# Sharing the restacking DMAs of the attention operands between the SP and Activation queues

A Trainium2 kernel in raw Bass, reviewed for correctness before it was run.

## The reference

~~~python
import numpy as np
import jax
import jax.numpy as jnp
def _softmax(x, axis=-1):
    return jax.nn.softmax(x, axis=axis)
def _gelu(x):
    return jax.nn.gelu(x, approximate=True)
def _silu(x):
    return jax.nn.silu(x)
def _sigmoid(x):
    return jax.nn.sigmoid(x)
def _layernorm(x, axis=-1, eps=1e-05):
    m = jnp.mean(x, axis=axis, keepdims=True)
    v = jnp.var(x, axis=axis, keepdims=True)
    return (x - m) / jnp.sqrt(v + eps)
def _scatter_add(tgt, idx, src, axis=0):
    return tgt.at[idx].add(src)
def _segment_sum(src, seg, n):
    return jax.ops.segment_sum(src, seg, n)
kernel_name = 'mk_lm_tower_d1_tok_ids1024_r4_fee1c9'
def setup_inputs(seed: int=0):
    np.random.seed(seed)
    _w = jnp.asarray
    def _rec_inputs():
        import jax
        import jax.numpy as jnp
        _rk = jax.random.key(seed)
        x = jax.random.randint(jax.random.fold_in(_rk, 1), (8, 256), 0, 31993, jnp.int32)
        return x
    x = _rec_inputs()
    def _L0_tok_setup():
        import jax, jax.numpy as jnp
        import numpy as np
        VOCAB_SIZE = 8000
        EMBED_DIM = 256
        def _trunc_normal(key, shape, lo=-3.0, hi=3.0):
            return jax.random.truncated_normal(key, lo, hi, shape, dtype=jnp.float32)
        key = jax.random.key(seed)
        k_x, k_w = jax.random.split(key)
        x = jax.random.randint(k_x, (4, 512), 0, VOCAB_SIZE, dtype=jnp.int64 if jax.config.read('jax_enable_x64') else jnp.int32)
        embeddings = _trunc_normal(k_w, (VOCAB_SIZE, EMBED_DIM))
        return {'x': x, 'embeddings': embeddings}
    _L0_tok_all = _L0_tok_setup()
    _L0_tok_in = {k: v for k, v in _L0_tok_all.items() if k in ('embeddings',)}
    del _L0_tok_all
    def _L0_attn_setup():
        import jax, jax.numpy as jnp
        import numpy as np
        N_HEADS = 16
        def _rotate_half(t):
            shp = t.shape
            t2 = t.reshape(*shp[:-1], shp[-1] // 2, 2)
            return jnp.stack((-t2[..., 1], t2[..., 0]), axis=-1).reshape(shp)
        key = jax.random.key(seed)
        k1, k2, k3 = jax.random.split(key, 3)
        B, N, D = (2, 512, 256)
        x = jax.random.normal(k1, (B, N, D), dtype=jnp.float32)
        w_qkv = jax.random.normal(k2, (D, 3 * D), dtype=jnp.float32) * D ** (-0.5)
        w_proj = jax.random.normal(k3, (D, D), dtype=jnp.float32) * D ** (-0.5)
        return {'x': x, 'w_qkv': w_qkv, 'w_proj': w_proj}
    _L0_attn_all = _L0_attn_setup()
    _L0_attn_in = {k: v for k, v in _L0_attn_all.items() if k in ('w_qkv', 'w_proj')}
    del _L0_attn_all
    def _L0_ffn_setup():
        import jax, jax.numpy as jnp
        import numpy as np
        B, S, H, E = (2, 2048, 256, 8)
        SCALE = 0.5
        key = jax.random.key(seed)
        k1, k2 = jax.random.split(key)
        x = jax.random.normal(k1, (B, S, H), dtype=jnp.float32)
        gate_w = jax.random.normal(k2, (E, H), dtype=jnp.float32) * 0.02
        coeff = SCALE * (1.0 + 0.05 * jnp.arange(E, dtype=jnp.float32))
        expert_w = coeff[:, None, None] * jnp.eye(H, dtype=jnp.float32)
        return {'x': x, 'gate_w': gate_w, 'expert_w': expert_w}
    _L0_ffn_all = _L0_ffn_setup()
    _L0_ffn_in = {k: v for k, v in _L0_ffn_all.items() if k in ('gate_w', 'expert_w')}
    del _L0_ffn_all
    return {'x': x, 'L0_tok_embeddings': _L0_tok_in['embeddings'], 'L0_attn_w_qkv': _L0_attn_in['w_qkv'], 'L0_attn_w_proj': _L0_attn_in['w_proj'], 'L0_ffn_gate_w': _L0_ffn_in['gate_w'], 'L0_ffn_expert_w': _L0_ffn_in['expert_w']}
def reference(x, L0_tok_embeddings, L0_attn_w_qkv, L0_attn_w_proj, L0_ffn_gate_w, L0_ffn_expert_w):
    import jax
    import jax.numpy as jnp
    def _L0_tok_ref(x, embeddings):
        import jax, jax.numpy as jnp
        import numpy as np
        VOCAB_SIZE = 8000
        EMBED_DIM = 256
        def _trunc_normal(key, shape, lo=-3.0, hi=3.0):
            return jax.random.truncated_normal(key, lo, hi, shape, dtype=jnp.float32)
        vocab_size = embeddings.shape[0]
        onehot = (x[..., None] == jnp.arange(vocab_size)).astype(embeddings.dtype)
        return jnp.einsum('...v,vd->...d', onehot, embeddings)
    def _L0_attn_ref(x, w_qkv, w_proj):
        import jax, jax.numpy as jnp
        import numpy as np
        N_HEADS = 16
        def _rotate_half(t):
            shp = t.shape
            t2 = t.reshape(*shp[:-1], shp[-1] // 2, 2)
            return jnp.stack((-t2[..., 1], t2[..., 0]), axis=-1).reshape(shp)
        B, N, D = x.shape
        H = N_HEADS
        hd = D // H
        qkv = x @ w_qkv
        qkv = qkv.reshape(B, N, 3, H, hd).transpose(2, 0, 3, 1, 4)
        q, k, v = (qkv[0], qkv[1], qkv[2])
        inv_freq = 1.0 / 10000.0 ** (jnp.arange(0, hd, 2, dtype=jnp.float32) / hd)
        freqs = jnp.arange(N, dtype=jnp.float32)[:, None] * inv_freq[None, :]
        sin = jnp.repeat(jnp.sin(freqs), 2, axis=-1)[None, None]
        cos = jnp.repeat(jnp.cos(freqs), 2, axis=-1)[None, None]
        q = q * cos + _rotate_half(q) * sin
        k = k * cos + _rotate_half(k) * sin
        scale = hd ** (-0.5)
        attn = jax.nn.softmax(jnp.einsum('bhqd,bhkd->bhqk', q, k) * scale, axis=-1)
        out = jnp.einsum('bhqk,bhkd->bhqd', attn, v)
        out = out.transpose(0, 2, 1, 3).reshape(B, N, D)
        return out @ w_proj
    def _L0_ffn_ref(x, gate_w, expert_w):
        import jax, jax.numpy as jnp
        import numpy as np
        B, S, H, E = (2, 2048, 256, 8)
        SCALE = 0.5
        scores = jnp.einsum('bsh,eh->bse', x, gate_w)
        chosen = jnp.argmax(scores, axis=-1)
        onehot = jax.nn.one_hot(chosen, gate_w.shape[0], dtype=x.dtype)
        expert_out = jnp.einsum('bsh,efh->bsef', x, expert_w)
        return x + jnp.einsum('bsef,bse->bsf', expert_out, onehot)
    h = _L0_tok_ref(x, L0_tok_embeddings)
    h = h + _L0_attn_ref(_layernorm(h, axis=-1), L0_attn_w_qkv, L0_attn_w_proj)
    h = h + _L0_ffn_ref(_layernorm(h, axis=-1), L0_ffn_gate_w, L0_ffn_expert_w)
    return h
_drawn_inputs = setup_inputs
def setup_inputs(seed=0):
    import zlib
    import numpy as np
    out = dict(_drawn_inputs(seed))
    spreads = {}
    factors = {}
    for name, (base, spread) in spreads.items():
        noise = np.random.default_rng([zlib.crc32(name.encode()), seed]).standard_normal(out[name].shape)
        drawn = base * np.exp(spread * noise) if base else spread * noise
        out[name] = jnp.asarray(drawn.astype(out[name].dtype))
    for name, factor in factors.items():
        out[name] = (out[name] * factor).astype(out[name].dtype)
    return out
~~~

## The kernel before

This version passed the check below.

Parts that the change does not touch are left out, as marked.

~~~python
from contextlib import ExitStack
import numpy as np
import concourse.bass as bass
from concourse import mybir
F32 = mybir.dt.float32
F32R = mybir.dt.float32r
I32 = mybir.dt.int32
U32 = mybir.dt.uint32
ALU = mybir.AluOpType
ACT = mybir.ActivationFunctionType
AX = mybir.AxisListType
P = 128
EPS = 1e-5
RING = 8
STRIP = 32
N_EXP = 8
STACKS = 3
VALS = 3
def rope_tables(n, hd):
    inv = (1.0 / np.float32(10000.0) ** (np.arange(0, hd, 2, dtype=np.float32) / np.float32(hd))).astype(np.float32)
    angle = np.arange(n, dtype=np.float32)[:, None] * inv[None, :]
    cos = np.repeat(np.cos(angle), 2, axis=-1)
    sin = np.repeat(np.sin(angle), 2, axis=-1)
    sin[:, 0::2] *= -1
    both = np.stack([cos, sin], axis=1).astype(np.float32)
    return np.ascontiguousarray(both.reshape(n // P, P, 2, hd).transpose(1, 0, 2, 3))
def tower(nc, x, emb, w_qkv, w_proj, gate_w, expert_w, rope, ramp, out):
    NB, N, _ = out.shape
    V, D = emb.shape
    HD = rope.shape[3]
    NH = D // HD
    NT = N // P
    C = D // P
    GROUPS = NH // 4
    SCALE = float(HD) ** -0.5
    KS = 3 * HD
    KM = KS + 2
    assert NT == 2 and C == 2 and NH == 16 and HD == 16 and NB % 2 == 0
    with ExitStack() as ctx:
        def sb(name, shape, dt=F32):
            return ctx.enter_context(nc.sbuf_tensor(name, shape, dt))
        def bank(name):
            return ctx.enter_context(nc.psum_tensor(name, [P, 512], F32))
        def sem(name):
            return ctx.enter_context(nc.semaphore(name))
        rope_sb = sb("rope_sb", [P, NT, 2, HD])
        ramp_sb = sb("ramp_sb", [P, N_EXP])
        ident = sb("ident", [P, P])
# ... lines 49 to 66 left out
        x_l = sb("x_l", [P, C, NT, P], F32R)
        rope_a = sb("rope_a", [P, NT, 2 * NH, HD])
        rope_b = sb("rope_b", [P, NT, 2 * NH, HD])
        qk = sb("qk", [P, NT, 4, HD, 8])
        parts = sb("parts", [P, 2, 4, N], F32R)
        Q_LOW, Q_HIGH, K_HIGH, K_LOW = range(4)
        with nc.sbuf_tensor("ew_raw", [P, C, N_EXP * D], F32) as ew_raw:
            pass
        late_stacks = sb("late_stacks", [P, 8, 2, N], F32R)
        stacks = [sb(f"stacks{i}", [P, 8, 2, N], F32R) for i in range(2)] + [late_stacks]
        vals = [sb(f"vals{i}", [P, NT, NH, STRIP]) for i in range(VALS)]
        neg_max = sb("neg_max", [P, 2, NT, 8])
        max_parts = sb("max_parts", [P, 2, NT, 2, 2, 4], F32R)
# ... lines 80 to 84 left out
        o_t = sb("o_t", [P, GROUPS, N])
        o_rs = sb("o_rs", [P, NT, NH])
        o_n = sb("o_n", [P, NT, NH, HD])
        o_h = sb("o_h", [P, C, NT, P], F32R)
        o_l = sb("o_l", [P, C, NT, P], F32R)
# ... lines 90 to 105 left out
        def pair_of_banks(name):
            return ctx.enter_context(nc.psum_tensor(name, [P, 2, 512], F32))
# ... lines 108 to 118 left out
        h_zero, filled, pool_filled, ident_ok, identr_ok = map(sem, "h_zero filled pool_filled ident_ok identr_ok".split())
        wqkv_h_ok, wqkv_l_ok, wp_h_ok, wp_l_ok = map(sem, "wqkv_h_ok wqkv_l_ok wp_h_ok wp_l_ok".split())
        ew_h_ok, ew_l_ok, gw_h_ok, gw_l_ok = map(sem, "ew_h_ok ew_l_ok gw_h_ok gw_l_ok".split())
        f_stats, f_moments, f_var, f_rstd, f_normed = map(sem, "f_stats f_moments f_var f_rstd f_normed".split())
        xt_ps, xh_ok, xl_ok, v_ps, v_ok, qk_ps = map(sem, "xt_ps xh_ok xl_ok v_ps v_ok qk_ps".split())
        roped, rotated, qkt_ps, qkh_ok, qkl_ok, ones_ok = map(
            sem, "roped rotated qkt_ps qkh_ok qkl_ok ones_ok".split())
        ones_in = sem("ones_in")
        stack_in = sem("stack_in")
        s_ps, max_ok, mh_ok, ml_ok, mt_ps, mt_ok = map(sem, "s_ps max_ok mh_ok ml_ok mt_ps mt_ok".split())
        m_in = [sem("m_in0"), sem("m_in1")]
        t_ps, exp_ok, o_ps, o_ok = map(sem, "t_ps exp_ok o_ps o_ok".split())
        ot_ps, ors_ok, on_ok, ont_ps, oh_ok, ol_ok, proj_ps, h1_ok = map(
            sem, "ot_ps ors_ok on_ok ont_ps oh_ok ol_ok proj_ps h1_ok".split())
        g_stats, g_moments, g_var, g_rstd, g_normed, base_ok = map(
            sem, "g_stats g_moments g_var g_rstd g_normed base_ok".split())
        yt_ps, yh_ok, yl_ok, gate_ps, gate_ok, gatet_ps, score_ok, top_ok, at_ok, mask_ok = map(
            sem, "yt_ps yh_ok yl_ok gate_ps gate_ok gatet_ps score_ok top_ok at_ok mask_ok".split())
        exp_ps, acc_ok, res_ok, out_ok = map(sem, "expert_ps acc_ok res_ok out_ok".split())
        SLOTS = 16
        VISITS = 8
        UNITS = 8
        FRONT = dict(stats=-8, norm=-6, x=-5, x_low=-4, qk0=-3, qk1=-1, rotate0=-2, rotate1=0, t0=1, low0=2, t1=3, low1=4, v=5)
        EARLY = dict(stats=-8, norm=-6, x=-5, x_low=-4, qk0=-3, qk1=-2, rotate0=-2, rotate1=-1, t0=0, low0=1, t1=1, low1=2, v=3)
        SECOND = dict(stats=-13, norm=-13, x=-12, x_low=-11, qk0=-10, qk1=-9, rotate0=-9, rotate1=-8, t0=-6, low0=-5, t1=-5,
                      low1=-4, v=-3)
        POST = dict(o0=2, o1=4, norm0=3, norm1=5, on=6, o_low=7, proj=8, residual=9, stats=10, g_norm=11,
                    y=12, y_low=13, gate=14, gate_t=15, choose=15)
        LAST = dict(o0=2, o1=2, norm0=3, norm1=3, on=4, o_low=5, proj=6, residual=7, stats=7, g_norm=8,
                    y=9, y_low=10, gate=11, gate_t=12, choose=12)
        def early(k):
            return k < 4
        def front(k, what):
            table = SECOND if k == 1 else EARLY if early(k) else FRONT
            return SLOTS * (k - 2) + table[what]
        def post(k, what):
            return SLOTS * (k + 1) + (LAST if last(k) else POST)[what]
        def batches(when, what, g):
            return [k for k in range(NB) if when(k, what) == g]
        def here(b, k):
            return 0 <= b + k < NB
        def steps(step):
            for b in range(-3, NB + 2):
                step(b, b % 2)
        def front_bank(k, t):
            return e_bank if early(k) and t == 1 else f_bank
        def first(b):
            return b == -2
        def second(b):
            return b == -1
        def score_pair(b, v):
            return t_pair if b == 0 and v % 2 else s_pair
        def maxima_slot(b):
            return 9 if b < 3 else 11
        def place(h):
            return 64 * (h % 2), h // 2
        def head(h):
            return 8 * (h % 2) + h // 2
        def expert_banks(b):
            return [e_bank, f_bank] + s_bank if b >= NB - 3 else [e_bank]
        def unit_in(b, s):
            slots = (0, 1, 2, 3, 5, 7, 8, 10) if b == NB else (1, 3, 5, 7, 9, 11, 13, 14) if b == NB - 1 else tuple(range(0, NH, 2))
            return slots.index(s) if s in slots else None
        def last(b):
            return b == NB - 1
        def strips_bank(b, t):
            return t_bank[0] if last(b) and t == 1 else m_bank
        def wait(engine, semaphore, value):
            if value > 0:
                engine.wait_ge(semaphore, value)
        block = ctx.enter_context(nc.Block())
        @block.sync
        def _(sp):
            sp.sem_inc(out_ok, 16)
            sp.dma_start(ids[:, :], x).then_inc(ids_in, 16)
            for c in range(C):
                sp.dma_start(wqkv_raw[:, c, :], w_qkv[c * P:(c + 1) * P, :]).then_inc(wqkv_in[c], 16)
            sp.dma_start(rope_sb[:, :, :, :], rope).then_inc(rope_in, 16)
            sp.dma_start(ramp_sb[:, :], ramp).then_inc(rope_in, 16)
            sp.dma_start(gw_raw[:, :, :], gate_w).then_inc(gw_in, 16)
            for b in range(2):
                sp.wait_ge(gathered[b], 16 * NT)
            sp.dma_start(wp_raw, w_proj.rearrange("(c p) n -> p c n", p=P)).then_inc(wp_in, 16)
            sp.dma_start(ew_raw[:, :, :], expert_w).then_inc(ew_in, 16)
            def maximum(b, u):
                wait(sp, mt_ok, b * 2 + u + 1)
                for half in range(2):
                    r = 64 * half + KS
                    sp.dma_start(stacks[b % STACKS][r:r + 2, 4 * u:4 * u + 4, 0, :].bitcast(F32),
                                 max_rows[8 * half:8 * half + 8, u, :].bitcast(F32)).then_inc(m_in[u], 16)
            def restack(b):
                wait(sp, qkl_ok, b * NT + NT)
                wait(sp, t_ps, (b - STACKS) * NH + NH)
                for half in range(2):
                    r = 64 * half
                    both = stacks[b % STACKS][r:r + HD, :, :, :].bitcast(F32)
                    sp.dma_start(both.rearrange("d j k n -> d j (k n)"),
                                 parts[:, half, Q_HIGH:K_HIGH + 1, :].bitcast(F32)).then_inc(stack_in, 16)
                    for i, (q_part, k_part) in enumerate(((Q_LOW, K_HIGH), (Q_HIGH, K_LOW))):
                        for k, part in enumerate((q_part, k_part)):
                            at = r + (i + 1) * HD
                            sp.dma_start(stacks[b % STACKS][at:at + HD, :, k, :].bitcast(F32),
                                         parts[:, half, part, :].bitcast(F32)).then_inc(stack_in, 16)
            def store(b):
                wait(sp, res_ok, b + 2)
                sp.dma_start(out[b].rearrange("(t p) d -> p t d", p=P), res[:, :, :]).then_inc(out_ok, 16)
            def step(b, p):
                if here(b, 0):
                    maximum(b, 1)
                if b == 0:
                    sp.wait_ge(ew_l_ok, 8)
                    ones_rows(2)
                if here(b, 2):
                    restack(b + 2)
                if here(b, 1):
                    maximum(b + 1, 0)
                if here(b, -2):
                    store(b - 2)
            sp.wait_ge(ones_ok, 1)
            def ones_rows(i):
                for half in range(2):
                    r = 64 * half + KS
                    sp.dma_start(stacks[i][r:r + 2, :, 1, :].bitcast(F32), ones[:, :]).then_inc(ones_in, 16)
            for i in range(2):
                ones_rows(i)
            steps(step)
            sp.wait_ge(out_ok, 16 * (NB + 1))
        @block.gpsimd
        def _(pool):
            g = nc.gpsimd
            pool.sem_inc(res_ok, 1)
            g.memset(ident[:, :], 0.0).then_inc(pool_filled, 1)
            g.memset(neg_half[:, :], -0.5).then_inc(pool_filled, 1)
            pool.wait_ge(pool_filled, 2)
            g.affine_select(out=ident[:, :], in_=ident[:, :], compare_op=ALU.not_equal, fill=1.0, base=0,
                            pattern=[[-1, P]], channel_multiplier=1).then_inc(ident_ok, 1)
            pool.wait_ge(ids_in, 16)
            def gather(b):
                for j in range(b * NT, (b + 1) * NT):
                    pool.wait_ge(h_zero, b + 1)
                    g.indirect_dma_start(h0[:, j, :], None, emb, bass.IndirectOffsetOnAxis(ap=ids[:, j:j + 1], axis=0),
                                         bounds_check=V - 1, oob_is_err=False).then_inc(gathered[b], 16)
            def f_rs_of(b):
                wait(pool, f_moments, b * NT + NT)
                g.tensor_scalar(f_ve[:, :], f_mv[:, :, 1], EPS, None, ALU.add).then_inc(f_var, 1)
                wait(pool, f_var, b + 1)
                g.tensor_tensor(f_rs[:, :], f_ve[:, :], neg_half[:, :], ALU.pow).then_inc(f_rstd, 1)
            def rotated_sum(b, t):
                wait(pool, roped, b * 2 * NT + 2 * t + 2)
                g.tensor_tensor(qk[:, t, :, :, :].rearrange("p g d j -> p g j d"),
                                rope_a[:, t, :, :].rearrange("p (g j) d -> p g j d", j=8),
                                rope_b[:, t, :, :].rearrange("p (g j) d -> p g j d", j=8),
                                ALU.add).then_inc(rotated, 1)
            def g_rs_of(b):
                wait(pool, g_moments, b * NT + NT)
                g.tensor_scalar(g_ve[:, :], g_mv[:, :, 1], EPS, None, ALU.add).then_inc(g_var, 1)
                wait(pool, g_var, b + 1)
                g.tensor_tensor(g_rs[:, :], g_ve[:, :], neg_half[:, :], ALU.pow).then_inc(g_rstd, 1)
            def residuals(b):
                wait(pool, g_normed, b * NT + NT)
                g.tensor_tensor(base[:, :, :], h1[:, :, :], yn[:, :, :], ALU.add).then_inc(base_ok, 1)
            def finish(b):
                wait(pool, acc_ok, b * 16 + 17)
                wait(pool, out_ok, b * 16 + 16)
                g.tensor_tensor(res[:, :, :], acc[:, 0, :, :], acc[:, 1, :, :], ALU.add).then_inc(res_ok, 1)
            def expert_weights(ks):
                for k in ks:
                    pool.wait_ge(ew_h_ok, k + 1)
                    w = slice(k % 4 * 2 * D, (k % 4 + 1) * 2 * D)
                    g.tensor_tensor(ew_l[:, k // 4, w], ew_raw[:, k // 4, w], ew_h[:, k // 4, w].bitcast(F32),
                                    ALU.subtract).then_inc(ew_l_ok, 1)
            def gate_weights():
                pool.wait_ge(gw_h_ok, 1)
                g.tensor_tensor(gw_parts[:, :, 1, :], gw_raw[:, :, :], gw_parts[:, :, 0, :].bitcast(F32),
                                ALU.subtract).then_inc(gw_l_ok, 1)
            def step(b, p):
                for s in range(SLOTS):
                    g_at = SLOTS * b + s
                    for t in range(NT):
                        for k in batches(front, f"rotate{t}", g_at):
                            rotated_sum(k, t)
                    for k in batches(front, "stats", g_at):
                        f_rs_of(k)
                    for k in batches(post, "stats", g_at):
                        g_rs_of(k)
                    for k in batches(post, "g_norm", g_at):
                        residuals(k)
                    if s == 0 and here(b, -3):
                        finish(b - 3)
                    if s == 6 and b == -2:
                        gather(2)
                        gather(3)
                    if s == 6 and b in (-1, 0):
                        gather(2 * b + 6)
                        gather(2 * b + 7)
                    if s == 6 and b == -1:
                        gate_weights()
                    if s % 2 and b == -1:
                        expert_weights([s // 2])
                if b == NB + 1:
                    finish(b - 2)
            gather(0)
            gather(1)
            steps(step)
        @block.tensor
        def _(pe):
# ... lines 325 to 341 left out
            def project_v(b):
                wait(pe, qkl_ok, b * NT + NT)
                for t in range(NT):
                    m = product(f_bank[:, t * D:(t + 1) * D], lambda c: x_h[:, c, t, :], lambda c: x_l[:, c, t, :],
                                lambda c: wqkv_h[:, c, 2 * D:3 * D], lambda c: wqkv_l[:, c, 2 * D:3 * D])
                m.then_inc(v_ps, 1)
            def project_qk(b, t):
# ... lines 349 to 352 left out
                elif early(b):
                    wait(pe, qkl_ok, b * NT)
                else:
                    wait(pe, roped, b * 2 * NT + 2)
                product(front_bank(b, t)[:, :], lambda c: x_h[:, c, t, :], lambda c: x_l[:, c, t, :],
                        lambda c: wqkv_h[:, c, 0:2 * D], lambda c: wqkv_l[:, c, 0:2 * D]).then_inc(qk_ps, 1)
            def qk_transpose(b, t):
# ... lines 360 to 363 left out
                else:
                    wait(pe, qkh_ok, b * NT + 1)
                    wait(pe, qkl_ok, b * NT + 1)
                wait(pe, rotated, b * NT + t + 1)
                for i in range(4):
# ... lines 369 to 371 left out
            def scores_wait(b, v, half):
                if v == 0:
                    wait(pe, stack_in, b * 160 + 160)
                done = 2 * v - 2 if b == 0 else b * NH + 2 * v
                wait(pe, max_ok, done - half)
            def scores_tile(b, v, half, t):
                r, pair = place(2 * v + half)
                m = mm(score_pair(b, v)[:, half, t * N:(t + 1) * N], stacks[b % STACKS][r:r + KS, pair, 0, t * P:(t + 1) * P],
                       stacks[b % STACKS][r:r + KS, pair, 1, :], start=True, stop=True)
                if t == NT - 1:
                    m.then_inc(s_ps, 1)
# ... lines 383 to 389 left out
            def t_scores_wait(b, v, half):
                if v == 0 and b == 0:
                    pe.wait_ge(ones_in, 64)
                    pe.wait_ge(wp_l_ok, 1)
                    pe.wait_ge(gw_l_ok, 1)
                    pe.wait_ge(max_ok, NH)
                if v == 0 and b == 2:
                    pe.wait_ge(ones_in, 96)
                if v % 4 == 0:
                    wait(pe, m_in[v // 4], b * 32 + 32)
                wait(pe, exp_ok, b * NH + 2 * v + half - 1)
            def t_scores_tile(b, v, half, c):
                r, pair = place(2 * v + half)
                m = mm(t_pair[:, half, c * N:(c + 1) * N], stacks[b % STACKS][r:r + KM, pair, 1, c * P:(c + 1) * P],
                       stacks[b % STACKS][r:r + KM, pair, 0, :], start=True, stop=True)
                if c == NT - 1:
                    m.then_inc(t_ps, 1)
            def visit(b, v):
                for half in range(2):
# ... lines 409 to 424 left out
            def outputs(b, g):
                wait(pe, exp_ok, b * NH + 4 * g + 4)
                if g == 0 or g == 1 and maxima_slot(b + 1) == 9 or g == 2 and maxima_slot(b + 1) == 11:
                    outs_free(b, g)
# ... lines 429 to 445 left out
            def on_transpose(b):
                wait(pe, on_ok, b * NT + NT)
                for c in range(C):
                    for t in range(NT):
                        k = (c * NT + t) * P
                        m = tr(m_bank[:, k:k + P],
                               o_n[:, t, c * NH // C:(c + 1) * NH // C, :].rearrange("p h d -> p (h d)"), ident[:, :])
                m.then_inc(ont_ps, 1)
            def out_project(b):
# ... lines 455 to 466 left out
            def gate(b, p):
                wait(pe, yl_ok, b + 1)
                for c in range(C):
                    for part in (y_h[p], y_l[p]):
                        m = mm(m_bank[0:2 * N_EXP, 0:N], gw_parts[:, c, :, :].rearrange("p a e -> p (a e)"),
                               part[:, c, :, :].rearrange("p t n -> p (t n)"),
                               start=(c == 0 and part is y_h[p]), stop=(c == C - 1 and part is y_l[p]))
                m.then_inc(gate_ps, 1)
            def gate_transpose(b):
# ... lines 476 to 480 left out
            def experts(b, p, n, banks):
# ... lines 482 to 484 left out
                if b == NB - 3 and n == 1:
                    wait(pe, max_ok, NB * NH)
                same = b > NB - 3
                wait(pe, acc_ok, b * 16 + 2 * (n - len(banks) + 1 if same else max(n - len(banks) + 1, 0)) + 1)
                product(banks[n % len(banks)][:, :], lambda c: y_h[p][:, c, t, :], lambda c: y_l[p][:, c, t, :],
                        lambda c: ew_h[:, c, 2 * u * D:2 * (u + 1) * D],
                        lambda c: ew_l[:, c, 2 * u * D:2 * (u + 1) * D]).then_inc(exp_ps, 1)
            def step(b, p):
                for s in range(SLOTS):
                    g_at = SLOTS * b + s
                    if s % 2 == 0:
                        visit(b, s // 2)
                    if here(b, 0) and s == 3:
                        max_transpose(b, 1)
                    if here(b, 1) and s == maxima_slot(b + 1):
                        max_transpose(b + 1, 0)
                    for k in batches(post, "o1", g_at):
                        if not last(k):
                            o_transpose(k, 1)
                    for k in batches(post, "on", g_at):
                        on_transpose(k)
                    for k in batches(post, "proj", g_at):
                        if last(k):
                            out_project(k)
                    for k in batches(post, "y", g_at):
                        y_transpose(k)
                    for k in batches(post, "gate", g_at):
                        gate(k, k % 2)
                    for k in batches(post, "gate_t", g_at):
                        gate_transpose(k)
                    for k in batches(front, "x", g_at):
                        x_transpose(k)
                    for t in range(NT):
                        for k in batches(front, f"qk{t}", g_at):
                            project_qk(k, t)
                    for t in range(NT):
                        for k in batches(front, f"t{t}", g_at):
                            qk_transpose(k, t)
                    for k in batches(front, "v", g_at):
                        project_v(k)
                    if here(b, -1) and s == 1:
                        outputs(b - 1, 3)
                    if here(b, 0) and s in (5, 9, 13):
                        outputs(b, (s - 5) // 4)
                    if here(b, -2) and unit_in(b, s) is not None:
                        experts(b - 2, p, unit_in(b, s), expert_banks(b - 2))
                    for k in batches(post, "o0", g_at):
                        o_transpose(k, 0)
                        if last(k):
                            o_transpose(k, 1)
                    for k in batches(post, "proj", g_at):
                        if not last(k):
                            out_project(k)
            pe.wait_ge(ident_ok, 1)
            pe.wait_ge(identr_ok, 1)
            pe.wait_ge(filled, VALS)
            steps(step)
        @block.scalar
        def _(act):
            def copy(o, i):
                return nc.scalar.activation(o, i, ACT.Copy)
            def x_high(b):
                wait(act, xt_ps, b + 1)
                copy(x_h[:, :, :, :].rearrange("p c t n -> p (c t n)"), f_bank[:, :]).then_inc(xh_ok, 1)
            def values(b):
                wait(act, v_ps, b + 1)
                copy(vals[b % VALS][:, :, :, 0:HD], f_bank[:, :].rearrange("p (t h d) -> p t h d", t=NT, h=NH)).then_inc(v_ok, 1)
            def qk_high(b, t):
                wait(act, qkt_ps, b * NT + t + 1)
                wait(act, stack_in, b * 160)
                copy(parts[:, :, Q_HIGH:K_HIGH + 1, t * P:(t + 1) * P].rearrange("p i k n -> p k i n"),
                     front_bank(b, t)[:, :].rearrange("p (k i n) -> p k i n", k=2, i=2)).then_inc(qkh_ok, 1)
            def max_row(b, u):
                wait(act, mt_ps, b * 2 + u + 1)
                copy(max_rows[:, u, :], o_bank[0:16, N:2 * N]).then_inc(mt_ok, 1)
            def exp(b, v):
                if v % 2 == 0:
                    wait(act, o_ps, b * GROUPS + v // 2 - 1)
                for half in range(2):
                    wait(act, t_ps, b * NH + 2 * v + half + 1)
                    nc.scalar.activation(probs[:, (2 * v + half) % RING, :, :].rearrange("p c n -> p (c n)"), t_pair[:, half, :],
                                         ACT.Exp, scale=SCALE).then_inc(exp_ok, 1)
            def outputs(b, g):
                wait(act, o_ps, b * GROUPS + g + 1)
                if g == 0:
                    wait(act, ot_ps, b * NT)
                copy(o_t[:, g, :], o_bank[:, 0:N]).then_inc(o_ok, 1)
            def o_high(b):
                wait(act, ont_ps, b + 1)
                copy(o_h[:, :, :, :].rearrange("p c t n -> p (c t n)"), m_bank[:, :]).then_inc(oh_ok, 1)
            def y_high(b, p):
                wait(act, yt_ps, b + 1)
                copy(y_h[p][:, :, :, :].rearrange("p c t n -> p (c t n)"), m_bank[:, :]).then_inc(yh_ok, 1)
            def gate_row(b):
                wait(act, gate_ps, b + 1)
                copy(gate_rows[:, :], m_bank[0:2 * N_EXP, 0:N]).then_inc(gate_ok, 1)
            def expert_weights(k):
                if k == 0:
                    act.wait_ge(ew_in, 16)
                w = slice(k % 4 * 2 * D, (k % 4 + 1) * 2 * D)
                copy(ew_h[:, k // 4, w], ew_raw[:, k // 4, w]).then_inc(ew_h_ok, 1)
            def step(b, p):
                for s in range(SLOTS):
                    g_at = SLOTS * b + s
                    if here(b, 0) and s % 2 == 0:
                        exp(b, s // 2)
                    if here(b, 0) and s == 3:
                        max_row(b, 1)
                    if here(b, -1) and s == 1:
                        outputs(b - 1, 3)
                    for k in batches(front, "x", g_at):
                        x_high(k)
                    if here(b, 0) and s in (6, 10, 14):
                        outputs(b, (s - 6) // 4)
                    for k in batches(post, "on", g_at):
                        o_high(k)
                    for t in range(NT):
                        for k in batches(front, f"t{t}", g_at):
                            qk_high(k, t)
                    for k in batches(front, "v", g_at):
                        values(k)
                    if here(b, 1) and s == maxima_slot(b + 1):
                        max_row(b + 1, 0)
                    for k in batches(post, "y", g_at):
                        y_high(k, k % 2)
                    for k in batches(post, "gate", g_at):
                        gate_row(k)
                    if second(b) and s % 2:
                        expert_weights(s // 2)
                    if first(b) and s == 4:
                        act.wait_ge(wp_in, 16)
                        copy(wp_h[:, :, :], wp_raw).then_inc(wp_h_ok, 1)
                        act.wait_ge(gw_in, 16)
                        copy(gw_parts[:, :, 0, :], gw_raw[:, :, :]).then_inc(gw_h_ok, 1)
            for c in range(C):
                act.wait_ge(wqkv_in[c], 16)
                copy(wqkv_h[:, c, :], wqkv_raw[:, c, :]).then_inc(wqkv_h_ok, 1)
            act.wait_ge(filled, VALS)
            steps(step)
        @block.vector
        def _(dve):
            v = nc.vector
            def norm_stats(b, src, st, mv, stats, moments):
                for t in range(NT):
                    v.bn_stats(st[:, t, :], src(t)).then_inc(stats, 1)
                for t in range(NT):
                    wait(dve, stats, b * NT + t + 1)
                    v.bn_aggr(mv[:, t, :], st[:, t, :]).then_inc(moments, 1)
            def f_norm_a(b):
                dve.wait_ge(gathered[b], 16 * NT)
                norm_stats(b, lambda t: h0[:, b * NT + t, :], f_st, f_mv, f_stats, f_moments)
            def f_norm_b(b):
                wait(dve, f_rstd, b + 1)
                for t in range(NT):
                    v.tensor_scalar(xn[:, t, :], h0[:, b * NT + t, :], f_mv[:, t, 0:1], f_rs[:, t:t + 1],
                                    ALU.subtract, ALU.mult).then_inc(f_normed, 1)
            def x_low(b):
                wait(dve, xh_ok, b + 1)
                v.tensor_tensor(x_l[:, :, :, :].rearrange("p c t n -> p (c t n)"), f_bank[:, :],
                                x_h[:, :, :, :].rearrange("p c t n -> p (c t n)").bitcast(F32),
                                ALU.subtract).then_inc(xl_ok, 1)
            def rotate(b, t):
                if t == 0 and b == 0:
                    dve.wait_ge(rope_in, 32)
                wait(dve, qk_ps, b * NT + t + 1)
                src = front_bank(b, t)[:, :].rearrange("p (h d) -> p h d", d=HD)
                cos = rope_sb[:, t, 0:1, :].broadcast_to([P, 2 * NH, HD])
                v.tensor_tensor(rope_a[:, t, :, :], src, cos, ALU.mult).then_inc(roped, 1)
                swap = front_bank(b, t)[:, :].rearrange("p (h i two) -> p h i two", two=2, i=HD // 2)[:, :, :, ::-1]
                sin = rope_sb[:, t, 1:2, :].broadcast_to([P, 2 * NH, HD]).rearrange("p h (i two) -> p h i two", two=2)
                v.tensor_tensor(rope_b[:, t, :, :].rearrange("p h (i two) -> p h i two", two=2), swap, sin,
                                ALU.mult).then_inc(roped, 1)
            def qk_low(b, t):
                wait(dve, qkh_ok, b * NT + t + 1)
                v.tensor_tensor(parts[:, :, Q_LOW:K_LOW + 1:K_LOW - Q_LOW, t * P:(t + 1) * P].rearrange("p i k n -> p k i n"),
                                front_bank(b, t)[:, :].rearrange("p (k i n) -> p k i n", k=2, i=2),
                                parts[:, :, Q_HIGH:K_HIGH + 1, t * P:(t + 1) * P].rearrange("p i k n -> p k i n").bitcast(F32),
                                ALU.subtract).then_inc(qkl_ok, 1)
            def maximum(b, k):
                for half in (1, 0):
                    wait(dve, s_ps, b * NH + 2 * k + 2 - half)
                    v.tensor_reduce(neg_max[:, k // 4, :, 4 * half + k % 4],
                                    score_pair(b, k)[:, half, :].rearrange("p (t n) -> p t n", t=NT), AX.X, ALU.max,
                                    negate=True).then_inc(max_ok, 1)
            def max_split(b, u):
                wait(dve, max_ok, b * NH + 8 * u + 8)
                whole = neg_max[:, u, :, :].rearrange("p t (i j) -> p t i j", i=2)
                v.tensor_copy(max_parts[:, u, :, :, 0, :], whole).then_inc(mh_ok, 1)
                wait(dve, mh_ok, b * 2 + u + 1)
                v.tensor_tensor(max_parts[:, u, :, :, 1, :], whole,
                                max_parts[:, u, :, :, 0, :].bitcast(F32), ALU.subtract).then_inc(ml_ok, 1)
            def o_norm(b, t):
                wait(dve, ot_ps, b * NT + t + 1)
                o = strips_bank(b, t)[:, :].rearrange("p (h s) -> p h s", s=STRIP)
                v.reciprocal(o_rs[:, t, :], o[:, :, HD]).then_inc(ors_ok, 1)
                wait(dve, ors_ok, b * NT + t + 1)
                v.tensor_tensor(o_n[:, t, :, :], o[:, :, 0:HD],
                                o_rs[:, t, :].rearrange("p (h o) -> p h o", o=1).broadcast_to([P, NH, HD]),
                                ALU.mult).then_inc(on_ok, 1)
            def o_low(b):
                wait(dve, oh_ok, b + 1)
                v.tensor_tensor(o_l[:, :, :, :].rearrange("p c t n -> p (c t n)"), m_bank[:, :],
                                o_h[:, :, :, :].rearrange("p c t n -> p (c t n)").bitcast(F32),
                                ALU.subtract).then_inc(ol_ok, 1)
            def residual(b):
                wait(dve, proj_ps, b + 1)
                for t in range(NT):
                    v.tensor_tensor(h1[:, t, :], m_bank[:, t * D:(t + 1) * D], h0[:, b * NT + t, :],
                                    ALU.add).then_inc(h1_ok, 1)
            def g_norm_a(b):
                wait(dve, h1_ok, b * NT + NT)
                norm_stats(b, lambda t: h1[:, t, :], g_st, g_mv, g_stats, g_moments)
# ... lines 697 to 706 left out
            def choose(b, p):
                wait(dve, gatet_ps, b + 1)
                both = m_bank[:, N:N + NT * 2 * N_EXP].rearrange("p (t a e) -> p t e a", t=NT, a=2)
                v.tensor_reduce(score[:, :, :], both, AX.X, ALU.add).then_inc(score_ok, 1)
                wait(dve, score_ok, b + 1)
                for t in range(NT):
# ... lines 713 to 797 left out
            for i in range(VALS):
                v.memset(vals[i][:, :, :, HD:STRIP], 0.0).then_inc(h_zero, 1)
            dve.wait_ge(h_zero, NB + VALS)
            for i in range(VALS):
                v.memset(vals[i][:, :, :, HD:HD + 1], 1.0).then_inc(filled, 1)
            steps(step)
def kernel(x, L0_tok_embeddings, L0_attn_w_qkv, L0_attn_w_proj, L0_ffn_gate_w, L0_ffn_expert_w):
# ... lines 805 to 821 left out
    args = [nc.dram_tensor(f"in_{n}", a.shape, mybir.dt.from_np(a.dtype), kind="ExternalInput").ap()
            for n, a in arrays.items()]
    out = nc.dram_tensor("out", (*x.shape, d), F32, kind="ExternalOutput").ap()
# ... lines 825 to 828 left out
~~~

## The change

For each batch, ten DMAs copy the high and low parts of the rotated Q and K from `parts` into the partition layout of `stacks`, and SP issued all of them. The change leaves the five for partitions 0 to 47 on SP as `restack_first` and moves the five for partitions 64 to 111 to the Activation queue as `restack_second`, called right after `values(k)`. Both halves count into `stack_in`, so a batch still adds 160 and the waits on PE and ACT stay as they were. The aim is to save issue time on SP, so that the score matmuls of the next batch can start sooner.

~~~diff
--- before.py
+++ after.py
@@ -205,21 +205,20 @@
                 for half in range(2):
                     r = 64 * half + KS
                     sp.dma_start(stacks[b % STACKS][r:r + 2, 4 * u:4 * u + 4, 0, :].bitcast(F32),
                                  max_rows[8 * half:8 * half + 8, u, :].bitcast(F32)).then_inc(m_in[u], 16)
-            def restack(b):
+            def restack_first(b):
                 wait(sp, qkl_ok, b * NT + NT)
                 wait(sp, t_ps, (b - STACKS) * NH + NH)
-                for half in range(2):
-                    r = 64 * half
-                    both = stacks[b % STACKS][r:r + HD, :, :, :].bitcast(F32)
-                    sp.dma_start(both.rearrange("d j k n -> d j (k n)"),
-                                 parts[:, half, Q_HIGH:K_HIGH + 1, :].bitcast(F32)).then_inc(stack_in, 16)
-                    for i, (q_part, k_part) in enumerate(((Q_LOW, K_HIGH), (Q_HIGH, K_LOW))):
-                        for k, part in enumerate((q_part, k_part)):
-                            at = r + (i + 1) * HD
-                            sp.dma_start(stacks[b % STACKS][at:at + HD, :, k, :].bitcast(F32),
-                                         parts[:, half, part, :].bitcast(F32)).then_inc(stack_in, 16)
+                r = 0
+                both = stacks[b % STACKS][r:r + HD, :, :, :].bitcast(F32)
+                sp.dma_start(both.rearrange("d j k n -> d j (k n)"),
+                             parts[:, 0, Q_HIGH:K_HIGH + 1, :].bitcast(F32)).then_inc(stack_in, 16)
+                for i, (q_part, k_part) in enumerate(((Q_LOW, K_HIGH), (Q_HIGH, K_LOW))):
+                    for k, part in enumerate((q_part, k_part)):
+                        at = r + (i + 1) * HD
+                        sp.dma_start(stacks[b % STACKS][at:at + HD, :, k, :].bitcast(F32),
+                                     parts[:, 0, part, :].bitcast(F32)).then_inc(stack_in, 16)
             def store(b):
                 wait(sp, res_ok, b + 2)
                 sp.dma_start(out[b].rearrange("(t p) d -> p t d", p=P), res[:, :, :]).then_inc(out_ok, 16)
             def step(b, p):
@@ -228,9 +227,9 @@
                 if b == 0:
                     sp.wait_ge(ew_l_ok, 8)
                     ones_rows(2)
                 if here(b, 2):
-                    restack(b + 2)
+                    restack_first(b + 2)
                 if here(b, 1):
                     maximum(b + 1, 0)
                 if here(b, -2):
                     store(b - 2)
@@ -577,8 +576,20 @@
                 copy(y_h[p][:, :, :, :].rearrange("p c t n -> p (c t n)"), m_bank[:, :]).then_inc(yh_ok, 1)
             def gate_row(b):
                 wait(act, gate_ps, b + 1)
                 copy(gate_rows[:, :], m_bank[0:2 * N_EXP, 0:N]).then_inc(gate_ok, 1)
+            def restack_second(b):
+                wait(act, qkl_ok, b * NT + NT)
+                wait(act, t_ps, (b - STACKS) * NH + NH)
+                r = 64
+                both = stacks[b % STACKS][r:r + HD, :, :, :].bitcast(F32)
+                act.dma_start(both.rearrange("d j k n -> d j (k n)"),
+                             parts[:, 1, Q_HIGH:K_HIGH + 1, :].bitcast(F32)).then_inc(stack_in, 16)
+                for i, (q_part, k_part) in enumerate(((Q_LOW, K_HIGH), (Q_HIGH, K_LOW))):
+                    for k, part in enumerate((q_part, k_part)):
+                        at = r + (i + 1) * HD
+                        act.dma_start(stacks[b % STACKS][at:at + HD, :, k, :].bitcast(F32),
+                                     parts[:, 1, part, :].bitcast(F32)).then_inc(stack_in, 16)
             def expert_weights(k):
                 if k == 0:
                     act.wait_ge(ew_in, 16)
                 w = slice(k % 4 * 2 * D, (k % 4 + 1) * 2 * D)
@@ -602,8 +613,9 @@
                         for k in batches(front, f"t{t}", g_at):
                             qk_high(k, t)
                     for k in batches(front, "v", g_at):
                         values(k)
+                        restack_second(k)
                     if here(b, 1) and s == maxima_slot(b + 1):
                         max_row(b + 1, 0)
                     for k in batches(post, "y", g_at):
                         y_high(k, k % 2)
~~~

## The check

The check is the build for the chip, then a run in the instruction-level simulator with its race detector on. The run must end, and the outputs must be finite and agree with the reference within bounds. The ways it can end:

A. it passes
B. a data race: two accesses to the same memory (SBUF, PSUM or DRAM) that nothing orders, a PSUM bank conflict among them
C. a semaphore race: a wait that different increments can meet, or an increment or clear that is not ordered with a wait and can change what the wait sees
D. deadlock or hang: instructions wait on each other for ever, whether the build finds the cycle, the simulator stops, or the run times out
E. NaN or inf turns up in an output or on the way
F. wrong values: finite, but they differ from the reference by more than the check allows
G. a read of memory that was never written or still holds another tile's data, or an access out of bounds
H. the build refuses the kernel: no space, an operand or instruction that the hardware rules do not allow, or a check of the builder such as low-precision accumulation
I. the chip stops the program with an error

## The review, before the run

**Semaphore counts.** SP issues 5 DMAs and ACT issues 5, each adding 16, so `stack_in` gains 160 per batch as before. Batch b+1 cannot add early: both issuers wait on `qkl_ok`, which follows `qk_high(b+1)`, which holds on `wait(act, stack_in, b * 160)`. PE's `b * 160 + 160` is therefore met only when all ten DMAs of batch b have landed. Two queues now feed one semaphore, but the total is unambiguous.

**Deadlock.** `restack_second(k)` follows `values(k)`. That already waited for `v_ps`, and PE's `project_v` waits for the same `qkl_ok` value. The `t_ps` target, `(k - 3) * 16 + 16`, was passed in ACT's own `exp(k-3, 7)`. ACT issues `restack_second(k-1)` before `qk_high(k)` in every case: -29 before -22, -19 before 0, 3 before 16, 19 before 33. No cycle is found.

**`parts`.** The `qkl_ok` wait covers DVE's low parts, and through `qkh_ok` it covers ACT's high parts. The next overwrite waits on `stack_in`. Safe.

**`stacks` rows.** Half 1 writes partitions 64 to 111. The maxima and ones rows are 112 and 113, still written by SP. These are disjoint. Reuse after three batches is held by `t_ps`. Safe for `stacks[0]` and `stacks[1]`.

**`stacks[2]`.** This place deserves the least trust. `ew_raw` is allocated and released by `with ... as ew_raw: pass`, and `late_stacks` is allocated immediately after with the same 16 KiB per partition. The two occupy the same bytes. SP respects this at step 0 with `sp.wait_ge(ew_l_ok, 8)` before `ones_rows(2)` and `restack_first(2)`. When `restack` was wholly on SP, that wait also covered half 1.

ACT has no such wait. For batch 2 its `t_ps` target is `(2 - 3) * 16 + 16 = 0`, which `wait` skips. Only `qkl_ok >= 6` remains.

Does `qkl_ok >= 6` imply that Pool has finished reading `ew_raw`?

- It goes back through `qk_low(2,1)`, `qk_high(2,1)` and `qk_transpose(2,1)` to `rotated >= 6`, which is Pool's `rotated_sum(2, 1)`.
- `EARLY` has `rotate1=-1`, so that runs at b = -1, s = 15, at the top of the slot.
- `expert_weights([s // 2])` runs at the end of the same slot, so `expert_weights([7])` comes after `rotated_sum(2, 1)` in Pool's order.
- Reads 0 to 6 precede it. Read 7 does not.

Read 7 takes `ew_raw[:, 1, 1536:2048]`, flat elements 3584 to 4095 on all partitions. As `late_stacks` that is pair 7, both operands. `restack_second(2)` writes it on partitions 64 to 111 at b = 0, s = 3.

Other routes from Pool to ACT:

- `gw_l_ok`, through PE's `t_scores_wait`, comes from Pool at s = 6 of b = -1, too early.
- The next `f_rstd` (batch 3) is at global slot 8, and the gathers of step 0 are at slot 6, both too late.
- SP's `maximum(0, 0)` and `maximum(0, 1)` are issued before SP's `ew_l_ok` wait, so `m_in` carries nothing either.
- ACT's own `ew_raw` reads are ordered through its later `qkh_ok` and DVE's `qkl_ok`, but `ew_h_ok` runs from ACT to Pool, the wrong direction.

The Trainium skill's DMA page ("DMA: Bandwidth & Descriptors") says that DMAs from different issuers run on the same engines and that completion semaphores are what order them. SP's wait therefore does nothing for the ACT DMAs. Pool's read of chunk 7 and ACT's DMA write are unordered. In simulated time the read probably finishes first, so values may be right, but a detector that follows semaphores should report it.

**Shapes and numerics.** The access patterns are those of the old half 1, and plain copies on the Activation queue are allowed. No arithmetic changes.

Chances: A 10%, B 81%, C 4%, D 1%, E 0%, F 2%, G 1%, H 1%, I 0%.

Forecast: B

## The result

The version failed with a data race.

~~~text
RaceCondition: Single-core race (core 0)
WRITE(late_stacks) without proper synchronization with prior op READ(ew_raw) which is Pool instruction #41, but this WRITE is only synchronized with Pool instructions through #40. The current op is SDMA packets on HWDGE queue of Activation (qActDynamicHW) engines 0,1,2,3,4,5,6,7,8,9,10,11,12,13,14,15 (#10 on engine 0).
Prior Instruction I-288 :  PL TensorTensor wait:S[ew_h_ok]>=8 out=[dt.float32r@ew_l_set+3584:[[4096, 128], [1, 512]]] in=[dt.float32@ew_raw_set+3584:[[4096, 128], [1, 512]], dt.float32@ew_h_set+3584:[[4096, 128], [1, 512]]] op=AluOpType.subtract  update:S[ew_l_ok]++1
Current Instruction I-2844 : ACT DMACopy wait:S[qkl_ok]>=6 out=[dt.float32@late_stacks_set+262144:[[4096, 16], [512, 8], [1, 512]]] in=[dt.float32@parts_set+1280:[[2048, 128], [1, 1], [1, 512]]] queue=qActDynamicHW mode=Copy oob_is_err=True cce_op=AluOpType.bypass single_packet=False ant_dge_precooked=False  update:S[stack_in]+=16
~~~

## The repair

A later version passed the same check. Against the failing version:

~~~diff
--- before.py
+++ after.py
@@ -574,18 +574,20 @@
             def y_high(b, p):
                 wait(act, yt_ps, b + 1)
                 copy(y_h[p][:, :, :, :].rearrange("p c t n -> p (c t n)"), m_bank[:, :]).then_inc(yh_ok, 1)
             def gate_row(b):
                 wait(act, gate_ps, b + 1)
                 copy(gate_rows[:, :], m_bank[0:2 * N_EXP, 0:N]).then_inc(gate_ok, 1)
             def restack_second(b):
                 wait(act, qkl_ok, b * NT + NT)
                 wait(act, t_ps, (b - STACKS) * NH + NH)
+                if b == 2:
+                    act.wait_ge(ew_l_ok, 8)
                 r = 64
                 both = stacks[b % STACKS][r:r + HD, :, :, :].bitcast(F32)
                 act.dma_start(both.rearrange("d j k n -> d j (k n)"),
                              parts[:, 1, Q_HIGH:K_HIGH + 1, :].bitcast(F32)).then_inc(stack_in, 16)
                 for i, (q_part, k_part) in enumerate(((Q_LOW, K_HIGH), (Q_HIGH, K_LOW))):
                     for k, part in enumerate((q_part, k_part)):
                         at = r + (i + 1) * HD
                         act.dma_start(stacks[b % STACKS][at:at + HD, :, k, :].bitcast(F32),
                                      parts[:, 1, part, :].bitcast(F32)).then_inc(stack_in, 16)
~~~

## Why

**The shared bytes.** The lines `with nc.sbuf_tensor("ew_raw", [P, C, N_EXP * D], F32) as ew_raw:` and `pass` release the address of `ew_raw` at once, and `late_stacks` is allocated next with the same 4096 elements per partition. `stacks[2]` is `late_stacks`, so batch 2 is the first batch to write over the raw expert weights (`ones_rows(2)` on SP writes there too). Any writer there must come after Pool's eight subtractions in `expert_weights`, the last readers of `ew_raw`.

**What held before.** SP issued all ten DMAs of `restack(2)` in its step b = 0, after `sp.wait_ge(ew_l_ok, 8)`. One wait covered both halves because they were in one program order.

**What the change lost.** `restack_second` runs on ACT, which has no wait on `ew_l_ok`. For b = 2 it has two waits:

- `wait(act, t_ps, (b - STACKS) * NH + NH)` has the target (2 - 3) * 16 + 16 = 0, and the helper skips it.
- `wait(act, qkl_ok, b * NT + NT)` has the target 6. It is the wait printed on I-2844.

`qkl_ok` reaches back through `qkh_ok` and the transpose to `rotated` >= 6, which is `rotated_sum(2, 1)` on Pool. That runs in global slot -1, which is b = -1, s = 15. In the same slot, later in Pool's code, `expert_weights([s // 2])` runs chunk 7. The proof of order therefore stops one Pool instruction short. That agrees with "only synchronized with Pool instructions through #40" against a read that is #41.

**The message fits.**

- I-288 waits for `ew_h_ok` >= 8, so it is chunk 7. It reads from element 3584 = 2048 + 3 * 512 for 512 elements, on 128 partitions.
- I-2844 writes at 262144 = 64 * 4096, so it starts at partition 64 and covers 16 partitions and all eight pairs. Pair 7 is elements 3584 to 4095.
- Its source offset 1280 = 1024 + 256 is half 1, part `Q_HIGH`. It is the first DMA of `restack_second(2)`.

The other four DMAs of that call also touch pair 7 and are no better ordered. The run stopped at the first.

**The repair.** The lines `if b == 2:` and `act.wait_ge(ew_l_ok, 8)` are all of it. `ew_l_ok` rises by one as each subtraction completes and reaches 8 only after chunk 7. ACT then issues the DMAs, so the overwrite really does come after the read. This is a cure and not a silencing.

Batch 5, the next user of `stacks[2]`, follows in ACT's program order and needs no further wait on `ew_l_ok`. The later version passed, so the extra wait closes no deadlock cycle.

The evidence does not settle whether the failing version would have computed wrong values. In code order the read stands at slot -1 and the write at slot 3, so the read may usually win.

## On a chip

Yes, it could do harm. If Pool were late enough, the DMAs could replace rows 64 to 111 of `ew_raw` under chunk 7's subtraction, and `ew_l` would hold wrong low parts there in columns 1536 to 2047 of its second half. The Trainium skill's architecture page says that engines run independently and that unsynchronised access to the same memory is a real hazard; how often the order would flip on a chip is not shown.

## The review in hindsight

The review was right in both letter and place. Two steps decided it. The first was noticing that `ew_raw` and `late_stacks` occupy the same bytes and that SP waited on `ew_l_ok` where ACT did not. The second was following `qkl_ok` >= 6 back to `rotated_sum(2, 1)` and then reading the order inside Pool's slot 15, where `expert_weights([7])` comes after it.

Without that second step the ordering could have passed as transitive, since chunks 0 to 6 really are covered. The review also tried other routes from Pool to ACT and found each of them too early, too late or pointing the wrong way. The read in the message, I-288, with its element offset and its 128 partitions, is the one the review computed, and the write starts at partition 64, where the review placed it.

## What to carry to other kernels

When work moves from one engine's queue to another, list every wait that stood before it in the old program order, including waits written for a neighbouring call. Carry over those that protect the moved accesses, because a wait on SP does not by itself hold DMAs issued by ACT. Where two tensors share an address, check the first writer of the second on every queue against the last accesses of the first on every engine, with numbers. A chain of semaphores covers at most what the other engine completed before the increment, so read the order inside the slot itself.
